# A change to a kernel

A Trainium2 kernel in Tile. Each change is traced through the code before it is run; then its result is given, and at the end why.

## The inputs

The reference program's inputs, by name, type and shape:

~~~text
x: float32 [32, 128, 2048]
cond_128: float32 [32, 128]
fside_S_0: float32 [128]
L0_cond_W0: float32 [128, 128]
L0_cond_b0: float32 [128]
L0_cond_W1: float32 [128, 128]
L0_cond_b1: float32 [128]
L0_cond_W2: float32 [128, 8]
L0_cond_b2: float32 [8]
L0_cond_weight: float32 [8, 128, 128, 1]
L0_cond_bias_k: float32 [8, 128]
L0_ffn_W: float32 [2048, 2048]
L0_ffn_bias: float32 [2048]
L0_ffn_A: float32 [16, 16, 2048]
L0_ffn_Bf: float32 [16, 2048, 16]
L0_ffn_coeffs: float32 [16]
L0_ffn_scales: float32 [16]
L1_cond_weight: float32 [128, 32, 9]
L1_cond_c_weight: float32 [128, 128]
L1_ffn_up: float32 [16, 128, 512]
L1_ffn_down: float32 [16, 512, 128]
L1_ffn_perm: int32 [2048]
~~~

## The kernel

This version passes the check below.

~~~python
from contextlib import ExitStack
import concourse.bass as bass
import concourse.tile as tile
from concourse import mybir
from concourse.masks import make_identity
from concourse._compat import with_exitstack
FP = mybir.dt.float32
I32 = mybir.dt.int32
AF = mybir.ActivationFunctionType
ALU = mybir.AluOpType
AX = mybir.AxisListType
PSUM = bass.MemoryType.PSUM
DRAM = bass.MemoryType.DRAM
P = 128
B = 32
L = 2048
QW = 512
KEXP = 8
GR = 4
GC = 32
TAPS = 9
NPH = 4
NK = 4
NM = QW // NK
NQ = QW // 2
NCH = L // P
NH = 16
MC = 4
GB = 4
NG = B // GB
GT = GB * P
SLOTS = 24
SMALLS = (
    ("cond", B), ("W0", P), ("b0", 1), ("W1", P), ("b1", 1), ("W2", KEXP), ("b2", KEXP),
    ("bias_k", KEXP), ("cw", GR * P), ("fside", GR),
)
ROUNDS = ("P1", "P2", "P6", "P7", "P5", "P3", "P4")
THIRD = ("P2", "P6", "P7", "P5", "P3")
SKIP = ()
@with_exitstack
def adaln_ffn_kernel(
    ctx: ExitStack,
    tc: tile.TileContext,
    x: bass.AP,
    xT: bass.AP,
    smalls: bass.AP,
    mixT: bass.AP,
    WT: bass.AP,
    fbias: bass.AP,
    A: bass.AP,
    BfT: bass.AP,
    coeffs: bass.AP,
    toep: bass.AP,
    ffw: bass.AP,
    perm: bass.AP,
    out: bass.AP,
):
    nc = tc.nc
    dram = ctx.enter_context(tc.tile_pool(name="dram", bufs=1, space=DRAM))
    const = ctx.enter_context(tc.tile_pool(name="const", bufs=1))
    agp = ctx.enter_context(tc.tile_pool(name="agp", bufs=2))
    big = ctx.enter_context(tc.tile_pool(name="big", bufs=SLOTS))
    psum = ctx.enter_context(tc.tile_pool(name="psum", bufs=1, space=PSUM))
    banks = [psum.tile([P, QW], FP, name=f"bank{i}", tag=f"bank{i}") for i in range(8)]
    def slot(name, shape=(P, L)):
        return big.tile(list(shape), FP, name=name, tag="s")
    def bank():
        return banks.pop(0)
    def done(*ps):
        banks.extend(ps)
    def halves(t):
        return [t[:, r * NQ : (r + 1) * NQ] for r in range(2)]
    def scratch(name, shape=(P, L)):
        return dram.tile(list(shape), FP, name=name, tag=name)
    hx_d = [scratch(f"hx_d{g}", (L, 2, GT)) for g in range(NG)]
    wb_d = {
        (kh, oh, kc): scratch(f"wb_d{kh}{oh}{kc}")
        for kh in range(2) for oh in range(2) for kc in range(4)
    }
    t2_d = {kc: scratch(f"t2_d{kc}") for kc in range(4)}
    t3_d = {kc: scratch(f"t3_d{kc}") for kc in range(4)}
    w1_d = scratch("w1_d", (1, L))
    red_d = scratch("red_d", (P, L // GC))
    tw_d = scratch("tw_d")
    te_d = scratch("te_d", (P, KEXP * P))
    ag_d = [scratch(f"ag_d{i}") for i in range(B // NCH)]
    part_d = {
        (n, g): scratch(f"{n}_d{g}")
        for n in ("s1", "s2", "s3", "p1", "u1", "u2", "u3", "c00", "c01", "c10", "c11")
        for g in range(NG)
    }
    ident = const.tile([B, B], FP, name="ident", tag="ident")
    make_identity(nc, ident)
    mix = const.tile([P, KEXP, P], FP, name="mix", tag="mix")
    att_bc = const.tile([P, B * KEXP], FP, name="att_bc", tag="att_bc")
    aggb = const.tile([P, B], FP, name="aggb", tag="aggb")
    ctxb = const.tile([P, GR, B], FP, name="ctxb", tag="ctxb")
    ctx34 = const.tile([P, GR, B], FP, name="ctx34", tag="ctx34")
    pos = const.tile([P, NH], I32, name="pos", tag="pos")
    row = const.tile([P, NH], I32, name="row", tag="row")
    orow = const.tile([P, NG, NH], I32, name="orow", tag="orow")
    wsc = const.tile([P, 2], FP, name="wsc", tag="wsc")
    cs = const.tile([P, 4], FP, name="cs", tag="cs")
    a_sb = [slot(f"a_sb{h}", (P, 2, 2, 4, P)) for h in range(2)]
    bf_sb = [slot(f"bf_sb{h}", (P, 2, 2, QW)) for h in range(2)]
    def a_load(h, k0, k1):
        for ki in range(2):
            i0 = (2 * h + ki) * QW
            nc.sync.dma_start(
                a_sb[h][:, :, ki, k0:k1].rearrange("p c k i -> p c (k i)"),
                A[:, :, i0 + k0 * P : i0 + k1 * P],
            )
    def a_scale(h, k0, k1):
        for c in range(2):
            cols = a_sb[h][:, c, :, k0:k1]
            nc.vector.tensor_scalar(cols, cols, wsc[:, c : c + 1], None, ALU.mult)
    def b_load(h, q, o0=0, n=QW):
        i0 = (2 * h + q) * QW + o0
        nc.sync.dma_start(bf_sb[h][:, :, q, o0 : o0 + n], BfT[:, :, i0 : i0 + n])
    def warm_up():
        t = slot("warm", (P, QW))
        nc.vector.memset(t, 0.0)
        pw = bank()
        for _ in range(2):
            nc.tensor.matmul(pw, lhsT=t[:, 0:P], rhs=t, start=True, stop=True)
        done(pw)
    wsum = slot("wsum", (P, 2, 2, QW))
    def w_load(kh, oh, kc):
        t = slot(f"w_{kh}{oh}{kc}", (P, 2, 2, QW))
        nc.sync.dma_start(t.rearrange("p k o c -> p (k o c)"), WT[kh, oh, kc])
        return t
    def w_store(k, t):
        nc.gpsimd.dma_start(wb_d[k], t.rearrange("p k o c -> p (k o c)"))
    def w_make(k, t, between=lambda: None):
        kh, oh, kc = k
        for oi in range(2):
            for ki in range(2):
                pw = bank()
                n = QW // 2 if k == (0, 0, 0) and oi == 0 else QW
                for o0 in range(0, QW, n):
                    for c in range(2):
                        nc.tensor.matmul(
                            pw[:, o0 : o0 + n], lhsT=a_sb[kh][:, c, ki, kc],
                            rhs=bf_sb[oh][:, c, oi, o0 : o0 + n], start=(c == 0), stop=(c == 1),
                        )
                nc.vector.tensor_tensor(t[:, ki, oi], pw, t[:, ki, oi], ALU.add)
                done(pw)
                between()
        w_store(k, t)
    def a_combine(kh, tt):
        s = slot(f"sa_{kh}", (P, 4, 4, P))
        x11, x12, x21, x22 = (a_sb[kh][:, c, ki] for ki in range(2) for c in range(2))
        tt(s[:, 0], x21, x22, ALU.add)
        tt(s[:, 1], s[:, 0], x11, ALU.subtract)
        tt(s[:, 2], x11, x21, ALU.subtract)
        tt(s[:, 3], x12, s[:, 1], ALU.subtract)
        return {
            "P1": x11, "P2": x12, "P3": s[:, 3], "P4": x22,
            "P5": s[:, 0], "P6": s[:, 1], "P7": s[:, 2],
        }
    def b_combine(oh, tt):
        t = slot(f"tb_{oh}", (P, 4, QW))
        b11, b12, b21, b22 = (bf_sb[oh][:, c, oi] for c in range(2) for oi in range(2))
        parts = [
            (t[:, 0], b12, b11), (t[:, 1], b22, t[:, 0]), (t[:, 2], b22, b12), (t[:, 3], b21, t[:, 1])
        ]
        def part():
            if parts:
                tt(*parts.pop(0), ALU.subtract)
        return part, {
            "P1": b11, "P2": b21, "P3": b22, "P4": t[:, 3],
            "P5": t[:, 0], "P6": t[:, 1], "P7": t[:, 2],
        }
    def w_make_two(ks, ts, sa, tb):
        pxs, pys, pzs = ([bank() for _ in ks] for _ in range(3))
        def product(n, ps, first, last, ki, oi):
            for (_, _, kc), p, t in zip(ks, ps, ts):
                nc.tensor.matmul(
                    p, lhsT=sa[n][:, kc], rhs=tb[n], start=first, stop=last, skip_group_check=True
                )
                nc.vector.tensor_tensor(t[:, ki, oi], p, t[:, ki, oi], ALU.add)
        product("P1", pxs, True, False, 0, 0)
        product("P2", pzs, True, True, 0, 0)
        done(*pzs)
        product("P6", pxs, False, False, 0, 1)
        product("P5", pys, True, False, 1, 1)
        product("P7", pxs, False, False, 1, 1)
        product("P3", pys, False, True, 0, 1)
        done(*pys)
        product("P4", pxs, False, True, 1, 0)
        done(*pxs)
        for k, t in zip(ks, ts):
            w_store(k, t)
    def row_sums(oh, t):
        for ki in range(2):
            nc.vector.tensor_tensor(wsum[:, oh], wsum[:, oh], t[:, ki], ALU.add)
    def inner_weights(name, ts, between=lambda kc: None):
        t1, t2, t4 = (slot(f"{name}_t{k}", (P, 4, QW)) for k in (1, 2, 4))
        tt = nc.gpsimd.tensor_tensor
        for kc, t in enumerate(ts):
            between(kc)
            b11, b12, b21, b22 = (t[:, ki, oi] for ki in range(2) for oi in range(2))
            tt(t1[:, kc], b12, b11, ALU.subtract)
            tt(t2[:, kc], b22, t1[:, kc], ALU.subtract)
            tt(t4[:, kc], b21, t2[:, kc], ALU.subtract)
        for t in ts:
            tt(t[:, 0, 1], t[:, 1, 1], t[:, 0, 1], ALU.subtract)
        return {
            "t4": t4,
            "P1": [t[:, 0, 0] for t in ts], "P2": [t[:, 1, 0] for t in ts],
            "P3": [t[:, 1, 1] for t in ts], "P7": [t[:, 0, 1] for t in ts],
            "P4": [t4[:, kc] for kc in range(4)], "P5": [t1[:, kc] for kc in range(4)],
            "P6": [t2[:, kc] for kc in range(4)],
        }
    def x_load(g, tp, kh):
        t = slot(f"xt_{g}{tp}{kh}", (P, 2, 2, QW))
        nc.sync.dma_start(t.rearrange("p k s c -> p (k s c)"), xT[g, tp, kh])
        return t
    def part_load(n, g, shape=(P, 2, 2, QW)):
        t = slot(f"{n}_{g}", shape)
        nc.sync.dma_start(t.rearrange("p k s c -> p (k s c)"), part_d[n, g])
        return t
    def part_store(n, g, t, eng=nc.gpsimd):
        eng.dma_start(part_d[n, g], t.rearrange("p k s c -> p (k s c)"))
    def pieces(out, a, b, op):
        for i in range(2):
            for j in range(2):
                nc.gpsimd.tensor_tensor(out[:, i, j], a[:, i, j], b[:, i, j], op)
    def x_loads(r, g):
        return {
            "P1": lambda: [x_load(g, 0, 0)],
            "P2": lambda: [x_load(g, 0, 1)],
            "P6": lambda: [x_load(g, 1, 0), x_load(g, 1, 1), x_load(g, 0, 0)],
            "P7": lambda: [part_load("s3", g)] if g > 1 else [x_load(g, 0, 0), x_load(g, 1, 0)],
            "P5": lambda: [part_load("s1", g)],
            "P4": lambda: [x_load(g, 1, 1)],
            "P3": lambda: [x_load(g, 0, 1), part_load("s2", g)],
        }[r]()
    def x_combine(r, g, ts):
        a = ts[0]
        tt = nc.gpsimd.tensor_tensor
        if r == "P6":
            b, c, a = ts
            pieces(b, b, c, ALU.add)
            part_store("s1", g, b, nc.scalar)
            pieces(a, b, a, ALU.subtract)
            part_store("s2", g, a, nc.scalar)
        elif len(ts) > 1:
            pieces(a, a, ts[1], ALU.subtract)
        xa[steps.index((r, g))] = a
        s = slot(f"s_{r}{g}", (P, 4, QW))
        a11, a12, a21, a22 = a[:, 0, 0], a[:, 1, 0], a[:, 0, 1], a[:, 1, 1]
        tt(s[:, 0], a21, a22, ALU.add)
        tt(s[:, 1], s[:, 0], a11, ALU.subtract)
        tt(s[:, 2], a11, a21, ALU.subtract)
        tt(s[:, 3], a12, s[:, 1], ALU.subtract)
        return {
            "P1": a11, "P2": a12, "P3": s[:, 3], "P4": a22,
            "P5": s[:, 0], "P6": s[:, 1], "P7": s[:, 2],
        }
    xa = {}
    ADDED = {
        "P1": [(None, "p1")],
        "P2": [("p1", "c00")],
        "P6": [("p1", "u1")],
        "P7": [("u1", "u2")],
        "P5": [("u1", "u3"), ("u2", "c11")],
        "P4": [("u2", "c10")],
        "P3": [("u3", "c01")],
    }
    def multiply(r, g, lhs, rhs, olds, between):
        px, py, pz = bank(), bank(), bank()
        accs = olds if olds[0] is not None else [slot(f"m_{r}{g}", (P, 2, 2, QW))]
        fresh = set()
        def add(si, oi, ps):
            for acc in accs:
                to = acc[:, si, oi]
                if olds[0] is not None or (si, oi) in fresh:
                    nc.vector.tensor_tensor(to, ps, to, ALU.add)
                else:
                    nc.scalar.copy(to, ps)
            fresh.add((si, oi))
        def product(k, ps, first, last):
            for kc in range(4):
                nc.tensor.matmul(
                    ps, lhsT=lhs[k][:, bass.ts(kc, P)], rhs=rhs[k][kc],
                    start=first and kc == 0, stop=last and kc == 3, skip_group_check=True,
                )
        product("P1", px, True, False)
        add(0, 0, px)
        between(0)
        product("P2", pz, True, True)
        add(0, 0, pz)
        done(pz)
        between(1)
        product("P6", px, False, False)
        add(0, 1, px)
        between(2)
        product("P5", py, True, False)
        add(1, 1, py)
        between(3)
        product("P7", px, False, False)
        add(1, 1, px)
        between(4)
        product("P3", py, False, True)
        add(0, 1, py)
        done(py)
        between(5)
        product("P4", px, False, True)
        add(1, 0, px)
        done(px)
        for (_, new), acc in zip(ADDED[r], accs):
            part_store(new, g, acc, nc.sync)
    def third_weights(name, rhs):
        ops, quarters = [], []
        for i, k in enumerate(("P2", "P4")):
            t = slot(f"{name}_q{i}", (P, 4, 2, NQ))
            q = {"P1": [], "P2": [], "P3": [], "P4": [], "P5": [], "P6": [], "P7": []}
            for kc in range(2):
                (r11, r12), (r21, r22) = (halves(rhs[k][2 * h + kc]) for h in range(2))
                for n, r in zip(q, (r11, r21, r22, t[:, 3, kc], t[:, 0, kc], t[:, 1, kc], t[:, 2, kc])):
                    q[n].append(r)
                if i == 0:
                    tt = nc.gpsimd.tensor_tensor
                    tt(t[:, 0, kc], r12, r11, ALU.subtract)
                    tt(t[:, 1, kc], r22, t[:, 0, kc], ALU.subtract)
                    tt(t[:, 2, kc], r22, r12, ALU.subtract)
                    tt(t[:, 3, kc], r21, t[:, 1, kc], ALU.subtract)
            quarters.append(q)
        (r11, r12), (r21, r22) = (
            [rhs["t4"][:, 2 * h : 2 * h + 2, n * NQ : (n + 1) * NQ] for n in range(2)]
            for h in range(2)
        )
        ops = [
            (t[:, 0], r12, r11), (t[:, 1], r22, t[:, 0]), (t[:, 2], r22, r12), (t[:, 3], r21, t[:, 1])
        ]
        return quarters, ops
    def in_pair(r, g):
        return r in THIRD and (r, g // 2) not in SKIP
    def third_inputs(i, eng):
        (x11, x12), (x21, x22) = (
            [xa[n][:, 1, :, h * NQ : (h + 1) * NQ] for h in range(2)] for n in (i, i + 1)
        )
        tt = eng.tensor_tensor
        t = slot(f"sq_{i}", (P, 4, 2, NQ))
        tt(t[:, 0], x21, x22, ALU.add)
        tt(t[:, 1], t[:, 0], x11, ALU.subtract)
        tt(t[:, 2], x11, x21, ALU.subtract)
        tt(t[:, 3], x12, t[:, 1], ALU.subtract)
        return {
            "P1": x11, "P2": x12, "P3": t[:, 3], "P4": x22,
            "P5": t[:, 0], "P6": t[:, 1], "P7": t[:, 2],
        }
    def multiply_third(r, g, lhs, rhs, olds, between, quarters, sq):
        px, py = bank(), bank()
        if sq:
            qx, qy, qz = bank(), bank(), bank()
            both = [held.pop(), olds]
        def add(si, oi, ps):
            for acc in olds:
                nc.vector.tensor_tensor(acc[:, si, oi], ps, acc[:, si, oi], ALU.add)
        def product(k, ps, first, last):
            for kc in range(4):
                nc.tensor.matmul(
                    ps, lhsT=lhs[k][:, bass.ts(kc, P)], rhs=rhs[k][kc],
                    start=first and kc == 0, stop=last and kc == 3, skip_group_check=True,
                )
        def quarter(k, ps, first, last, *to):
            if not sq:
                return
            for i, out in enumerate(halves(ps)):
                for kc in range(2):
                    nc.tensor.matmul(
                        out, lhsT=sq[k][:, i, bass.ts(kc, P)], rhs=quarters[i][k][kc],
                        start=first and i == 0 and kc == 0, stop=last and i == 1 and kc == 1,
                        skip_group_check=True,
                    )
            for b, h in to:
                for acc in both[b]:
                    part = acc[:, :, 0, h * NQ : (h + 1) * NQ]
                    nc.vector.tensor_tensor(
                        part, ps.rearrange("p (s n) -> p s n", s=2), part, ALU.add
                    )
        product("P1", px, True, False)
        add(0, 0, px)
        between(0)
        quarter("P1", qx if sq else None, True, False, (0, 0))
        quarter("P2", qz if sq else None, True, True, (0, 0))
        if sq:
            done(qz)
        product("P5", py, True, False)
        add(1, 1, py)
        between(1)
        quarter("P6", qx if sq else None, False, False, (0, 1))
        quarter("P5", qy if sq else None, True, False, (1, 1))
        product("P6", px, False, False)
        add(0, 1, px)
        between(2)
        quarter("P7", qx if sq else None, False, False, (1, 1))
        quarter("P3", qy if sq else None, False, True, (0, 1))
        if sq:
            done(qy)
        product("P3", py, False, True)
        add(0, 1, py)
        done(py)
        between(3)
        quarter("P4", qx if sq else None, False, True, (1, 0))
        if sq:
            done(qx)
        product("P7", px, False, True)
        add(1, 1, px)
        add(1, 0, px)
        done(px)
        between(4)
        between(5)
        if not sq:
            held.append(olds)
            return
        for b, accs in enumerate(both):
            for (_, new), acc in zip(ADDED[r], accs):
                part_store(new, g - 1 + b, acc, nc.sync)
    held = []
    def outer_weights(r, kc):
        def get(d):
            t = slot(f"wo_{r}{kc}", (P, 2, 2, QW))
            nc.sync.dma_start(t.rearrange("p k o c -> p (k o c)"), d)
            return t
        def w(kh, oh):
            return wb_d[kh, oh, kc]
        srcs = {
            "P6": [w(1, 1), w(0, 1), w(0, 0)],
            "P7": [t3_d[kc]],
            "P5": [w(0, 1), w(0, 0)],
            "P4": [w(1, 0), t2_d[kc]],
            "P3": [w(1, 1)],
        }[r]
        ts = [get(d) for d in srcs]
        def combine():
            def keep(d, t):
                nc.scalar.dma_start(d[kc], t.rearrange("p k o c -> p (k o c)"))
            if len(ts) > 1:
                pieces(ts[0], ts[0], ts[1], ALU.subtract)
            if len(ts) > 2:
                keep(t3_d, ts[0])
                pieces(ts[2], ts[0], ts[2], ALU.add)
                keep(t2_d, ts[2])
            return ts[-1 if len(ts) > 2 else 0]
        return combine
    ags = {}
    late, ins, pms, xgs, x1ts, va, vb, hts, open_ = {}, {}, {}, {}, {}, {}, {}, {}, {}
    def mixed_kernel(b, ks):
        if ks[0] == 0:
            ags[b] = agp.tile([P, P], FP, name=f"ags_{b}", tag="ag")
        ag = ags[b]
        for k in ks:
            att = att_bc[:, b * KEXP + k : b * KEXP + k + 1]
            if k == 0:
                nc.vector.tensor_scalar(ag, mix[:, 0], att, None, ALU.mult)
            else:
                nc.vector.scalar_tensor_tensor(ag, mix[:, k], att, ag, ALU.mult, ALU.add)
        if ks[-1] == KEXP - 1:
            nc.scalar.dma_start(ag_d[b // NCH][:, bass.ts(b % NCH, P)], ags.pop(b))
    def mix_loads(b):
        g, tp, s = b // GB, b % GB // 2, b % 2
        ag = agp.tile([P, P], FP, name=f"agl_{b}", tag="ag")
        nc.sync.dma_start(ag, ag_d[b // NCH][:, bass.ts(b % NCH, P)])
        u = slot(f"u_{b}", (P, NPH, QW))
        for oh in range(2):
            nc.sync.dma_start(
                u[:, 2 * oh : 2 * oh + 2].rearrange("p o c -> p (o c)"),
                part_d[f"c{tp}{oh}", g][:, s * 1024 : (s + 1) * 1024],
            )
        xt = slot(f"x_{b}", (P, NPH, QW))
        nc.sync.dma_start(xt.rearrange("p f n -> p (f n)"), x[b])
        ins[b] = u, xt, ag
    def mix_bias(b):
        xt = ins[b][1]
        for f in range(NPH):
            nc.gpsimd.tensor_tensor(xt[:, f], xt[:, f], late["fb"][:, f], ALU.add)
    def mix_begin(b):
        pms[b] = [bank() for f in range(NPH)]
        for f, pm in enumerate(pms[b]):
            nc.scalar.mul(pm, late["w1"][:, f], aggb[:, b : b + 1])
    def mix_work(b):
        u, xt, ag = ins.pop(b)
        c, j = divmod(b, 2)
        if j == 0:
            xgs[c] = [slot(f"xg_{c}_{i}", (P, 2, 2, QW)) for i in range(2)]
        for f, pm in enumerate(pms.pop(b)):
            nc.tensor.matmul(
                pm, lhsT=ag, rhs=u[:, f], start=False, stop=True, skip_group_check=True
            )
            nc.vector.tensor_tensor(xt[:, f], pm, xt[:, f], ALU.add)
            done(pm)
            for i in range(2):
                nc.sync.dma_start(
                    xgs[c][i][f * GC : (f + 1) * GC, :, j], xt[i * 2 * GC : (i + 1) * 2 * GC, f]
                )
    def store(c, o, h, t):
        g, j = c // 2, c % 2
        nc.sync.dma_start(
            hx_d[g][:, o, j * 2 * P : (j + 1) * 2 * P].rearrange(
                "(p h s) t -> p h s t", h=2, s=2 * NM // GC
            )[:, h],
            t.rearrange("p k s j r c -> p (k s) (j r c)"),
        )
    def rows_tile(name):
        return slot(name, (P, 2, NM // GC, 2, GR, GC))
    def rows(t, k, i, v):
        for r in range(2):
            nc.vector.transpose(
                t[:, k, :, :, 2 * i + r].rearrange("p s j c -> p j s c"),
                v[:, r].rearrange("p j (s c) -> p j s c", c=GC),
            )
    def residual_rows(c, j, h):
        if j == 0:
            x1ts[c, h] = rows_tile(f"x1t_{c}{h}")
        t = x1ts[c, h]
        for k in range(2):
            for i in range(2):
                n0 = (2 * h + k) * NM
                nc.vector.transpose(
                    t[:, k, :, j, 2 * i : 2 * i + 2].rearrange("p s r c -> p r s c"),
                    xgs[c][i][:, :, j, n0 : n0 + NM].rearrange("p r (s c) -> p r s c", c=GC),
                )
        if j == 1:
            store(c, 1, h, x1ts.pop((c, h)))
    def conv_inputs(c, i, part):
        xg = xgs[c][i].rearrange("p r j n -> p (r j) n")
        d = [xg[:, :, k * NM : (k + 1) * NM] for k in range(NK)]
        tt, stt = nc.vector.tensor_tensor, nc.vector.scalar_tensor_tensor
        low, high = xg[:, :, 0 : 2 * NM], xg[:, :, 2 * NM : 4 * NM]
        if i == 0 and part == 0:
            vb[c] = slot(f"vb_{c}", (P, 2, 2, 4 * NM))
        if part < 2:
            if part == 0:
                va[c, i] = slot(f"va_{c}{i}", (P, 4, 4 * NM))
            v = [va[c, i][:, q].rearrange("p (r m) -> p r m", r=4) for q in range(4)]
            oes = [
                vb[c][:, h].rearrange("p q (r m) -> p (q r m)", r=4).rearrange(
                    "p (r k m) -> p r (k m)", r=4, k=2
                )
                for h in (1 - i, i)
            ]
            (o0, e0), (o1, e1) = ((t[:, :, 0:NM], t[:, :, NM : 2 * NM]) for t in oes)
            if part == 0:
                stt(oes[0], low, -4.0, high, ALU.mult, ALU.add)
                tt(v[0], e0, o0, ALU.add)
                tt(oes[1], high, low, ALU.subtract)
                stt(v[2], o1, 2.0, e1, ALU.mult, ALU.add)
            else:
                tt(v[1], e0, o0, ALU.subtract)
                stt(v[3], o1, -2.0, e1, ALU.mult, ALU.add)
        else:
            v0, v5 = (vb[c][:, i, q].rearrange("p (r m) -> p r m", r=4) for q in range(2))
            stt(v0, d[1], -5.0, d[3], ALU.mult, ALU.add)
            stt(v5, d[2], -1.25, d[0], ALU.mult, ALU.add)
            w0, w5 = v0[:, :, 1:NM], v5[:, :, 0 : NM - 1]
            stt(w0, d[3][:, :, 0 : NM - 1], 4.0, w0, ALU.mult, ALU.add)
            stt(w5, d[0][:, :, 1:NM], 0.25, w5, ALU.mult, ALU.add)
    def conv_product(ps, k, i, v, first, last):
        for r, (out, rhs) in enumerate(zip(halves(ps), halves(v))):
            w = late["tw"][:, k - 1] if 1 <= k <= 4 else late["te"][:, k // 5]
            nc.tensor.matmul(
                out, lhsT=w[:, 2 * i + r], rhs=rhs,
                start=first and r == 0, stop=last and r == 1, skip_group_check=True,
            )
    def biased(out, ps, c, i, bias, scale):
        for r in range(2):
            for j in range(2):
                part = slice((2 * r + j) * NM, (2 * r + j + 1) * NM)
                b = 2 * c + j
                nc.scalar.activation(
                    out[:, part], ps[:, part], AF.Identity,
                    bias=bias[:, 2 * i + r, b : b + 1], scale=scale,
                )
    def conv_tile(c, i, name):
        return agp.tile([P, QW], FP, name=f"{name}_{c}{i}", tag=name, bufs=1)
    def conv_begin(c, i):
        px, py = bank(), bank()
        v = va[c, i]
        conv_product(px, 1, i, v[:, 0], True, False)
        conv_product(py, 3, i, v[:, 2], True, False)
        q, s = conv_tile(c, i, "cq"), conv_tile(c, i, "cs")
        biased(q, px, c, i, ctxb, 2.0)
        nc.scalar.mul(s, py, 2.0)
        open_[c, i] = px, py, q, s
    def conv_middle(c, i):
        px, py, q, s = open_[c, i]
        v = va[c, i]
        conv_product(px, 2, i, v[:, 1], False, False)
        conv_product(py, 4, i, v[:, 3], False, True)
        r = conv_tile(c, i, "cr")
        biased(r, py, c, i, ctxb, 2.0)
        nc.vector.tensor_tensor(q, q, px, ALU.subtract)
        nc.vector.tensor_tensor(s, s, py, ALU.subtract)
        nc.vector.tensor_tensor(v[:, 2], px, r, ALU.add)
        done(py)
        open_[c, i] = px, q, s, r
    def conv_end(c, i):
        px, q, s, r = open_.pop((c, i))
        y = va[c, i]
        pd = bank()
        conv_product(pd, 5, i, vb[c][:, i, 1], True, True)
        conv_product(px, 0, i, vb[c][:, i, 0], False, True)
        stt = nc.vector.scalar_tensor_tensor
        nc.vector.tensor_tensor(y[:, 1], q, s, ALU.add)
        stt(q, s, 4.0, q, ALU.mult, ALU.add)
        nc.vector.tensor_tensor(y[:, 3], pd, q, ALU.add)
        biased(y[:, 0], px, c, i, ctx34, 1.0)
        done(pd, px)
        stt(y[:, 0], r, 0.25, y[:, 0], ALU.mult, ALU.add)
    def conv_rows(c, i):
        if i == 0:
            hts[c] = [rows_tile(f"ht_{c}{h}") for h in range(2)]
        y = va.pop((c, i))
        for k in (1, 2, 3, 0):
            rows(hts[c][k // 2], k % 2, i, y[:, k].rearrange("p (r j m) -> p r j m", r=2, j=2))
        if i == 1:
            for h, t in enumerate(hts.pop(c)):
                store(c, 0, h, t)
    def stage(k, f):
        for c in range(B // 2):
            n = k - (8 * c - 21)
            if -2 <= n <= 9:
                f(c, n)
    def stage_first(c, n):
        if n in (-2, 1):
            mix_loads(2 * c + (n == 1))
        if n in (-1, 2):
            mix_bias(2 * c + (n == 2))
    def stage_second(c, n):
        if n in (6, 9):
            conv_middle(c, int(n == 9))
        if n in (5, 8):
            conv_inputs(c, int(n == 8), 1)
        if n in (0, 2):
            mix_begin(2 * c + n // 2)
    def stage_third(k):
        stage(k, third_products)
        stage(k, third_rest)
    def third_products(c, n):
        if n in (5, 8):
            conv_begin(c, int(n == 8))
        if n in (6, 9):
            conv_end(c, int(n == 9))
        if n in (0, 2):
            mix_work(2 * c + n // 2)
    def third_rest(c, n):
        if n in (6, 9):
            conv_rows(c, int(n == 9))
        if n == 3:
            residual_rows(c, 0, 0)
            residual_rows(c, 0, 1)
        if n in (4, 5, 7, 8):
            conv_inputs(c, int(n > 5), 2 * (n in (5, 8)))
        if n in (4, 5):
            residual_rows(c, 1, n - 4)
        if n == 8:
            xgs.pop(c)
    ws = []
    t_ring, gl_ring = [], []
    def rings():
        for i in range(3):
            t = slot(f"t_{i}", (P, 2, 2, GT))
            t_ring.extend(t[:, j] for j in range(2))
        for i in range(2):
            t = slot(f"gl_{i}", (P, MC, GT))
            gl_ring.extend(t[:, m] for m in range(MC))
    def gather(g, h, t):
        nc.gpsimd.indirect_dma_start(
            out=t.rearrange("p k t -> p (k t)"), out_offset=None,
            in_=hx_d[g].rearrange("l k t -> l (k t)"),
            in_offset=bass.IndirectOffsetOnAxis(ap=row[:, h : h + 1], axis=0),
        )
    def gather_two(k):
        for i in range(2):
            ts[k + i] = t_ring.pop(0)
            gather(*heads[k + i], ts[k + i])
    def ffn_up(g, h, t):
        gl = [gl_ring.pop(0) for m in range(MC)]
        w = ws[h // 2][:, h % 2]
        for m in range(MC):
            pu = bank()
            nc.tensor.matmul(
                pu, lhsT=w[:, m * P : (m + 1) * P], rhs=t[:, 0], start=True, stop=True
            )
            nc.scalar.activation(gl[m], pu, AF.Gelu)
            done(pu)
        return gl
    def ffn_down(g, h, gl, t):
        pd = bank()
        w = ws[h // 2][:, h % 2]
        for m in range(MC):
            nc.tensor.matmul(
                pd, lhsT=w[:, (MC + m) * P : (MC + m + 1) * P], rhs=gl[m],
                start=(m == 0), stop=(m == MC - 1),
            )
        gl_ring.extend(gl)
        nc.vector.tensor_tensor(t[:, 1], pd, t[:, 1], ALU.add)
        done(pd)
        nc.gpsimd.indirect_dma_start(
            out=out, out_offset=bass.IndirectOffsetOnAxis(ap=orow[:, g, h : h + 1], axis=0),
            in_=t[:, 1], in_offset=None,
        )
        t_ring.append(t)
    def pair(k):
        t = slot(f"ws{k}", (P, 2, 8 * P))
        nc.sync.dma_start(t.rearrange("p h w -> p (h w)"), ffw[k])
        ws.append(t)
    def late_loads():
        late["tw"] = slot("tw_l", (P, 4, GR, P))
        nc.sync.dma_start(late["tw"].rearrange("p k r c -> p (k r c)"), tw_d)
        late["w1"] = slot("w1", (P, NPH, QW))
        nc.sync.dma_start(late["w1"].rearrange("p f n -> p (f n)"), w1_d.to_broadcast([P, L]))
        late["fb"] = slot("fb", (P, NPH, QW))
        nc.sync.dma_start(
            late["fb"].rearrange("p f n -> p (f n)"), fbias.to_broadcast([P, L])
        )
    def small():
        sm = slot("small")
        used = [0]
        def take(rows, cols):
            used[0] += cols
            return sm[0:rows, used[0] - cols : used[0]]
        cond_s, w0, b0s, w1, b1s, w2, b2s, bk, cw, fb = (take(P, n) for _, n in SMALLS)
        nc.scalar.dma_start(sm[:, 0 : used[0]], smalls)
        nc.scalar.dma_start(pos, perm)
        nc.scalar.dma_start(mix, mixT)
        h0, h1 = take(P, B), take(P, B)
        lg, ex, att = (take(B, KEXP) for _ in range(3))
        mx, su, rs = (take(B, 1) for _ in range(3))
        adiag = take(B, B * KEXP)
        ones = take(P, P)
        nc.gpsimd.memset(ones, 1.0)
        yield
        p0 = bank()
        nc.tensor.matmul(p0[:, :B], lhsT=w0, rhs=cond_s, start=True, stop=True)
        nc.scalar.activation(h0, p0[:, :B], AF.Gelu, bias=b0s)
        done(p0)
        yield
        p1 = bank()
        nc.tensor.matmul(p1[:, :B], lhsT=w1, rhs=h0, start=True, stop=True)
        nc.scalar.activation(h1, p1[:, :B], AF.Gelu, bias=b1s)
        done(p1)
        yield
        p2 = bank()
        nc.tensor.matmul(p2[:B, :KEXP], lhsT=h1, rhs=w2, start=True, stop=True)
        nc.vector.tensor_tensor(lg, p2[:B, :KEXP], b2s[0:B], ALU.add)
        done(p2)
        nc.vector.tensor_reduce(mx, lg, AX.X, ALU.max)
        nc.vector.tensor_scalar(lg, lg, mx, None, ALU.subtract)
        nc.scalar.activation(ex, lg, AF.Exp)
        nc.vector.tensor_reduce(su, ex, AX.X, ALU.add)
        nc.vector.reciprocal(rs, su)
        nc.vector.tensor_scalar(att, ex, rs, None, ALU.mult)
        nc.vector.tensor_tensor(
            adiag.rearrange("b (c k) -> b c k", k=KEXP),
            ident.unsqueeze(2).to_broadcast([B, B, KEXP]),
            att.unsqueeze(1).to_broadcast([B, B, KEXP]),
            ALU.mult,
        )
        yield
        p3 = bank()
        nc.tensor.matmul(p3[:, : B * KEXP], lhsT=ones[0:B], rhs=adiag, start=True, stop=True)
        nc.vector.tensor_copy(att_bc, p3[:, : B * KEXP])
        done(p3)
        ab = att_bc.rearrange("p (b k) -> p b k", k=KEXP)
        nc.vector.tensor_scalar(aggb, ab[:, :, 0], bk[:, 0:1], None, ALU.mult)
        for k in range(1, KEXP):
            nc.vector.scalar_tensor_tensor(
                aggb, ab[:, :, k], bk[:, k : k + 1], aggb, ALU.mult, ALU.add
            )
        for r in range(GR):
            p4 = bank()
            nc.tensor.matmul(
                p4[:, :B], lhsT=cw[:, r * P : (r + 1) * P], rhs=cond_s, start=True, stop=True
            )
            nc.vector.tensor_scalar(ctxb[:, r], p4[:, :B], fb[:, r : r + 1], None, ALU.add)
            done(p4)
        nc.vector.tensor_scalar(ctx34, ctxb, 0.75, None, ALU.mult)
        nc.vector.tensor_scalar(row, pos, 3, 9, ALU.bitwise_and, ALU.logical_shift_left)
        nc.vector.tensor_scalar(
            orow[:, 0], pos, 0x1FC, None, ALU.bitwise_and
        )
        nc.vector.tensor_scalar(orow[:, 1], pos, 9, None, ALU.logical_shift_right)
        nc.vector.tensor_tensor(row, row, orow[:, 0], ALU.add)
        nc.vector.tensor_tensor(row, row, orow[:, 1], ALU.add)
        for g in range(NG):
            nc.vector.tensor_scalar(orow[:, g], pos, g * L, None, ALU.add)
        yield
        while len(made) < 16:
            yield
        wsq = slot("wsq", (P, NPH, 16, GC))
        red, four = take(P, 4 * 16), take(GC, 4 * 4 * 16)
        col, line = take(GC, 4 * 16), take(GC, 4 * 16)
        for o in range(NPH):
            nc.vector.transpose(wsq[:, o].rearrange("p j c -> p (j c)"), wsum[:, o // 2, o % 2])
            nc.vector.tensor_reduce(red[:, o * 16 : (o + 1) * 16], wsq[:, o], AX.X, ALU.add)
        yield
        nc.scalar.dma_start(red_d, red)
        yield
        nc.scalar.dma_start(
            four.rearrange("c (g j) -> c g j", g=4), red_d.rearrange("(g c) j -> c g j", g=4)
        )
        yield
        nc.vector.tensor_reduce(col, four.rearrange("c (g j) -> c j g", g=4), AX.X, ALU.add)
        nc.vector.transpose(line, col)
        yield
        nc.scalar.dma_start(
            w1_d.rearrange("u (h j c) -> (u j) h c", h=2, c=GC),
            line.rearrange("j (h c) -> j h c", c=GC),
        )
        yield
        tw, t1 = slot("tw", (P, 4, GR, P)), slot("t1", (P, 4, GR, P))
        nc.sync.dma_start(t1[:, 0:3], toep)
        yield
        yield
        T0, T1, T2 = (t1[:, i] for i in range(3))
        stt = nc.vector.scalar_tensor_tensor
        nc.vector.tensor_tensor(tw[:, 1], T0, T2, ALU.add)
        nc.scalar.mul(tw[:, 1], tw[:, 1], -1 / 6)
        yield
        stt(tw[:, 0], T1, -1 / 6, tw[:, 1], ALU.mult, ALU.add)
        stt(tw[:, 1], T1, 1 / 6, tw[:, 1], ALU.mult, ALU.add)
        yield
        stt(tw[:, 3], T2, 4.0, T0, ALU.mult, ALU.add)
        nc.scalar.mul(tw[:, 3], tw[:, 3], 1 / 12)
        yield
        stt(tw[:, 2], T1, 1 / 6, tw[:, 3], ALU.mult, ALU.add)
        stt(tw[:, 3], T1, -1 / 6, tw[:, 3], ALU.mult, ALU.add)
        nc.sync.dma_start(tw_d, tw.rearrange("p k r c -> p (k r c)"))
        yield
        nc.scalar.mul(T0, T0, 0.25)
        nc.scalar.mul(T1, T2, 4.0)
        nc.sync.dma_start(te_d, t1[:, 0:2].rearrange("p k r c -> p (k r c)"))
        yield
    ctx.enter_context(tc.manual_schedule())
    made = []
    blocks = [
        (kh, oh, kc) for kh, oh in ((0, 0), (0, 1), (1, 1), (1, 0)) for kc in range(4)
    ]
    steps = [(r, g) for r in ROUNDS for g in range(NG)]
    warm_up()
    nc.sync.dma_start(cs, coeffs)
    nc.vector.tensor_tensor(wsc, cs[:, 0:2], cs[:, 2:4], ALU.mult)
    a_load(0, 0, 1)
    a_scale(0, 0, 1)
    b_load(0, 0, 0, QW // 2)
    b_load(0, 0, QW // 2, QW // 2)
    b_load(0, 1)
    a_load(0, 1, 4)
    a_scale(0, 1, 4)
    wt = {k: w_load(*k) for k in blocks[0:2]}
    xs = {0: [x_load(0, 0, 0)]}
    for k in blocks[2:4]:
        wt[k] = w_load(*k)
    for q in range(2):
        b_load(1, q)
    for k in blocks[4:6]:
        wt[k] = w_load(*k)
    nc.gpsimd.memset(wsum, 0.0)
    lhs, sa, tb = {}, {}, {}
    sa[0] = a_combine(0, nc.gpsimd.tensor_tensor)
    first = [wt.pop(k) for k in blocks[0:4]]
    part, tb[1] = b_combine(1, nc.vector.tensor_tensor)
    def make_first(kc):
        t = first[kc]
        if kc == 3:
            w_make(blocks[kc], t, part)
        else:
            w_make(blocks[kc], t)
        made.append(blocks[kc])
        if kc == 2:
            lhs[0] = x_combine(*steps[0], xs.pop(0))
        nc.gpsimd.tensor_tensor(wsum[:, 0, 1], wsum[:, 0, 1], t[:, 0, 1], ALU.add)
    rhs = inner_weights("P1", first, make_first)
    a_load(1, 0, 4)
    unsummed, unsummed_first = [], list(first)
    olds = {}
    chain = small()
    nxt, waiting, ts = {}, {}, {}
    heads = [(g, h) for g in range(NG) for h in range(NH)]
    def olds_load(i):
        r, g = steps[i]
        olds[i] = [old and part_load(old, g) for old, _ in ADDED[r]]
    for i, (r, g) in enumerate(steps):
        ri = i // NG
        last_round = ri + 1 == len(ROUNDS)
        if i + 1 < len(steps):
            if i + 1 not in xs:
                xs[i + 1] = x_loads(*steps[i + 1])
            if not last_round:
                lhs[i + 1] = x_combine(*steps[i + 1], xs.pop(i + 1))
                if r in THIRD and g == 0:
                    quarters, quarter_ops = third_weights(r, rhs)
                if in_pair(r, g) and g % 2 == 0 and g > 0 and r != "P6":
                    sq = third_inputs(i, nc.gpsimd)
        if i == 0:
            olds_load(0)
        if i + 1 < len(steps) and not last_round:
            olds_load(i + 1)
        ahead = i + 2 < len(steps) and ri > 0 and not last_round
        if ahead and steps[i + 2][0] != "P6":
            xs[i + 2] = x_loads(*steps[i + 2])
        if g == NG - (1 if ri else 2) and ri < len(ROUNDS) - 1:
            nxt = inner_weights(ROUNDS[ri + 1], [nxt[kc] for kc in range(4)])
        if ri == 0:
            ks = blocks[4 + 2 * g : 6 + 2 * g]
            if ks:
                two = [wt.pop(k) for k in ks]
                w_make_two(ks, two, sa[ks[0][0]], tb[ks[0][1]])
                made.extend(ks)
                if g == 1:
                    a_scale(1, 0, 4)
                    sa[1] = a_combine(1, nc.gpsimd.tensor_tensor)
                if g == 3:
                    part, tb[0] = b_combine(0, nc.gpsimd.tensor_tensor)
                    for _ in range(4):
                        part()
                for k, t in zip(ks, two):
                    unsummed.append((k[1], t))
                    if k[:2] == (1, 0):
                        nxt[k[2]] = t
        elif ri + 1 < len(ROUNDS):
            for k, combine in waiting.items():
                nxt[k] = combine()
            waiting = {}
            if 2 <= g < 6:
                waiting[g - 2] = outer_weights(ROUNDS[ri + 1], g - 2)
        if last_round and g == 0:
            late_loads()
        if last_round and g == 2:
            late["te"] = mix.rearrange("p (k r) c -> p k r c", k=2)
            nc.sync.dma_start(mix.rearrange("p k c -> p (k c)"), te_d)
        k0 = 3 * (g - NG)
        if last_round:
            stage(k0, stage_first)
        def between(j):
            b = (ri - 1) * (NG - 2) + g + 1 if ri > 0 else g - (NG - 2)
            if (g in range(1, NG - 1) if ri > 0 else g >= NG - 2) and b < B and j < KEXP // 2:
                mixed_kernel(b, (2 * j, 2 * j + 1))
            if ri == 0 and j == 2:
                for k in blocks[6 + 2 * g : 8 + 2 * g]:
                    wt[k] = w_load(*k)
            if r in THIRD and j < 4 and quarter_ops:
                nc.vector.tensor_tensor(*quarter_ops.pop(0), ALU.subtract)
            if j == 3 and ahead and steps[i + 2][0] == "P6":
                xs[i + 2] = x_loads(*steps[i + 2])
            if ri == 0 and j in (1, 3) and unsummed:
                row_sums(*unsummed.pop())
            if ri == 0 and j == 5 and unsummed_first:
                t = unsummed_first.pop(0)
                tt = nc.vector.tensor_tensor
                tt(wsum[:, 0, 0], wsum[:, 0, 0], t[:, 0, 0], ALU.add)
                tt(wsum[:, 0], wsum[:, 0], t[:, 1], ALU.add)
            if last_round:
                if j == 3 and i + 1 < len(steps):
                    lhs[i + 1] = x_combine(*steps[i + 1], xs.pop(i + 1))
                    olds_load(i + 1)
                if j in (2, 4):
                    stage(k0 + j // 2, stage_first)
                if j % 2:
                    stage_third(k0 + j // 2)
                else:
                    stage(k0 + j // 2, stage_second)
        if ri == 0 and g > 1:
            other = x_load(g, 1, 0)
        if in_pair(r, g):
            multiply_third(
                r, g, lhs.pop(i), rhs, olds.pop(i), between, quarters, sq if g % 2 else None
            )
        else:
            multiply(r, g, lhs.pop(i), rhs, olds.pop(i), between)
        if ri == 0 and g > 1:
            pieces(other, xa[i], other, ALU.subtract)
            part_store("s3", g, other)
        xa.pop(i - 1, None)
        if in_pair(r, g) and g % 2 == 0 and (g == 0 or r == "P6"):
            sq = third_inputs(i, nc.vector)
        next(chain, None)
        if i > 5:
            next(chain, None)
        if last_round and g >= 6:
            pair(g - 6)
        if last_round and g == 7:
            rings()
            gather_two(0)
        if g == NG - 1 and ri + 1 < len(ROUNDS):
            rhs = nxt
            nxt = {}
    before = None
    for k, (g, h) in enumerate(heads):
        if k % 2 == 0 and k + 2 < len(heads):
            gather_two(k + 2)
        stage(k, stage_first)
        if k % 2 == 0 and k // 2 + 2 < NH // 2:
            pair(k // 2 + 2)
        t = ts.pop(k)
        gl = ffn_up(g, h, t)
        stage(k, stage_second)
        if before is not None:
            ffn_down(*before)
        stage_third(k)
        before = (g, h, gl, t)
    ffn_down(*before)
def kernel(**inputs):
    import numpy as np
    import concourse.bacc as bacc
    from concourse.bass_utils import run_bass_kernel_spmd
    a = {k: np.asarray(v) for k, v in inputs.items()}
    order = np.arange(L).reshape(NM, NK, NPH).transpose(2, 1, 0).ravel()
    chan = np.arange(P).reshape(2, 2, GC).transpose(0, 2, 1).ravel()
    cw = a["L1_cond_weight"].reshape(GR, GC, GC, TAPS)
    toep = np.zeros((NPH, GC, 3, GR, NPH, GC), cw.dtype)
    for i in range(NPH):
        for j in range(NPH):
            for s in range(3):
                k = NPH * (s - 1) + i - j + TAPS // 2
                if 0 <= k < TAPS:
                    toep[i, :, s, :, j, :] = cw[:, :, :, k].transpose(2, 0, 1)
    WT = a["L0_ffn_W"].T[:, order].reshape(2, 2, 4, P, 2, 2, QW)
    xT = a["x"].reshape(NG, 2, 2, P, 2, 2, 4, P)
    down = a["L1_ffn_down"].reshape(NH, MC, P, P).transpose(0, 2, 1, 3).reshape(NH, P, MC * P)
    ffw = np.concatenate([a["L1_ffn_up"], down], axis=2)
    cw1 = a["L1_cond_c_weight"].T.reshape(P, GR, 1, GC)
    smalls = {
        "cond": a["cond_128"].T,
        "W0": a["L0_cond_W0"],
        "b0": a["L0_cond_b0"],
        "W1": a["L0_cond_W1"],
        "b1": a["L0_cond_b1"],
        "W2": a["L0_cond_W2"],
        "b2": np.tile(a["L0_cond_b2"], (P, 1)),
        "bias_k": a["L0_cond_bias_k"].T[chan],
        "cw": np.tile(cw1, (1, 1, NPH, 1)),
        "fside": np.tile(a["fside_S_0"].reshape(GR, GC).T, (NPH, 1)),
    }
    laid = {
        "x": a["x"][:, chan][:, :, order],
        "xT": xT.transpose(0, 1, 4, 7, 5, 2, 6, 3).reshape(NG, 2, 2, P, L),
        "smalls": np.concatenate([smalls[n].reshape(P, w) for n, w in SMALLS], axis=1),
        "mixT": a["L0_cond_weight"][..., 0].transpose(2, 0, 1)[:, :, chan],
        "WT": WT.transpose(0, 4, 2, 3, 1, 5, 6).reshape(2, 2, 4, P, L),
        "fbias": a["L0_ffn_bias"].reshape(1, L)[:, order],
        "A": a["L0_ffn_A"].reshape(2, P, L).transpose(1, 0, 2),
        "BfT": a["L0_ffn_Bf"].transpose(0, 2, 1).reshape(2, P, L).transpose(1, 0, 2)[:, :, order],
        "coeffs": np.concatenate(
            [np.repeat(a[f"L0_ffn_{n}"], 16).reshape(2, P).T for n in ("coeffs", "scales")], axis=1
        ),
        "toep": toep.reshape(P, 3, GR, P),
        "ffw": ffw.reshape(NH // 2, 2, P, 8 * P).transpose(0, 2, 1, 3).reshape(NH // 2, P, L),
        "perm": a["L1_ffn_perm"].reshape(NH, P).T,
    }
    nc = bacc.Bacc("TRN2", target_bir_lowering=False, num_devices=1)
    arrays, args = {}, []
    for name, v in laid.items():
        v = np.ascontiguousarray(v)
        arrays[f"in_{name}"] = v
        args.append(
            nc.dram_tensor(f"in_{name}", v.shape, mybir.dt.from_np(v.dtype), kind="ExternalInput").ap()
        )
    args.append(nc.dram_tensor("out_0", (NG * L, GT), FP, kind="ExternalOutput").ap())
    with tile.TileContext(nc) as tc:
        adaln_ffn_kernel(tc, *args)
    r = run_bass_kernel_spmd(nc, [arrays], core_ids=[0])
    o = r.results[0]["out_0"].reshape(NG, L, GB, P)
    return np.ascontiguousarray(o.transpose(0, 2, 3, 1)).reshape(B, P, L)
~~~

## The check

Each version is built for the chip and then run in the instruction-level simulator with its race detector on. The run must end, and the outputs must be finite and agree with the reference within bounds. A version can fail by a data race, a semaphore race, a deadlock, NaN or inf, wrong values, a read of memory that it has not written, or a refusal by the build. The simulator fills memory that was never written with NaN and refuses most reads of bytes that still belong to an earlier tile. Tile gives a tile its slot at its first write; tiles of one tag take their slots in the order in which the code first writes them, while other ready work may be reordered; a deadlock over slots is found when the kernel is built. The race detector takes semaphore waits and drains, with what follows from them, as order. Queue order serves between TensorE's matmuls and transposes, except in the row-tile case below; on another engine it does not order a compute instruction's write after an earlier compute instruction's read, whatever the distance. It also counts as data races, when nothing orders them, two engines on one PSUM bank and 32-partition quadrant, reads included; two matmuls from different row tiles of one tiling mode into one bank and quadrant; and two Pool instructions in which different Q7 cores both read or both write the same 16 partitions, the cores being counted from each operand's start partition. A wait on an engine's compute instruction covers its earlier compute instructions. Most reads of SBUF or PSUM bytes last written under another tensor's name are refused, padding included.

## Change 1, to the kernel above

~~~diff
--- before.py
+++ after.py
@@ -36,7 +36,7 @@
 )
 ROUNDS = ("P1", "P2", "P6", "P7", "P5", "P3", "P4")
 THIRD = ("P2", "P6", "P7", "P5", "P3")
-SKIP = ()
+SKIP = (("P2", 3), ("P6", 3), ("P5", 3))
 @with_exitstack
 def adaln_ffn_kernel(
     ctx: ExitStack,
@@ -86,7 +86,7 @@
     ag_d = [scratch(f"ag_d{i}") for i in range(B // NCH)]
     part_d = {
         (n, g): scratch(f"{n}_d{g}")
-        for n in ("s1", "s2", "s3", "p1", "u1", "u2", "u3", "c00", "c01", "c10", "c11")
+        for n in ("s1", "s2", "s3", "c00", "c01", "c10", "c11")
         for g in range(NG)
     }
     ident = const.tile([B, B], FP, name="ident", tag="ident")
@@ -259,27 +259,39 @@
             "P5": s[:, 0], "P6": s[:, 1], "P7": s[:, 2],
         }
     xa = {}
-    ADDED = {
-        "P1": [(None, "p1")],
-        "P2": [("p1", "c00")],
-        "P6": [("p1", "u1")],
-        "P7": [("u1", "u2")],
-        "P5": [("u1", "u3"), ("u2", "c11")],
-        "P4": [("u2", "c10")],
-        "P3": [("u3", "c01")],
+    SUMS = {
+        "P1": (None, ("c00", "c01"), None),
+        "P2": (None, ("c00",), ALU.add),
+        "P6": (None, ("c01",), ALU.add),
+        "P7": ("c01", ("c11", "c10"), None),
+        "P5": (None, ("c01", "c11"), ALU.add),
+        "P3": (None, ("c01",), ALU.add),
+        "P4": (None, ("c10",), ALU.add),
     }
-    def multiply(r, g, lhs, rhs, olds, between):
+    def sum_store(r, g, acc):
+        for n in SUMS[r][1]:
+            if SUMS[r][2]:
+                nc.gpsimd.dma_start(
+                    part_d[n, g], acc.rearrange("p k s c -> p (k s c)"), accum_op=SUMS[r][2]
+                )
+            else:
+                part_store(n, g, acc, nc.sync)
+    def put(acc, fresh, si, oi, ps):
+        to = acc[:, si, oi]
+        if (si, oi) in fresh:
+            nc.vector.tensor_tensor(to, ps, to, ALU.add)
+        else:
+            nc.scalar.copy(to, ps)
+            fresh.update([(si, oi), (si, oi, 0), (si, oi, 1)])
+    def begin(r, g, old):
+        if old is not None:
+            return old, {(si, oi, *h) for si in range(2) for oi in range(2) for h in ((), (0,), (1,))}
+        return slot(f"m_{r}{g}", (P, 2, 2, QW)), set()
+    def multiply(r, g, lhs, rhs, acc, between):
         px, py, pz = bank(), bank(), bank()
-        accs = olds if olds[0] is not None else [slot(f"m_{r}{g}", (P, 2, 2, QW))]
-        fresh = set()
+        acc, fresh = acc
         def add(si, oi, ps):
-            for acc in accs:
-                to = acc[:, si, oi]
-                if olds[0] is not None or (si, oi) in fresh:
-                    nc.vector.tensor_tensor(to, ps, to, ALU.add)
-                else:
-                    nc.scalar.copy(to, ps)
-            fresh.add((si, oi))
+            put(acc, fresh, si, oi, ps)
         def product(k, ps, first, last):
             for kc in range(4):
                 nc.tensor.matmul(
@@ -309,8 +321,7 @@
         product("P4", px, False, True)
         add(1, 0, px)
         done(px)
-        for (_, new), acc in zip(ADDED[r], accs):
-            part_store(new, g, acc, nc.sync)
+        stores.append((r, g, acc))
     def third_weights(name, rhs):
         ops, quarters = [], []
         for i, k in enumerate(("P2", "P4")):
@@ -351,14 +362,14 @@
             "P1": x11, "P2": x12, "P3": t[:, 3], "P4": x22,
             "P5": t[:, 0], "P6": t[:, 1], "P7": t[:, 2],
         }
-    def multiply_third(r, g, lhs, rhs, olds, between, quarters, sq):
+    def multiply_third(r, g, lhs, rhs, acc, between, quarters, sq):
         px, py = bank(), bank()
+        acc, fresh = acc
         if sq:
             qx, qy, qz = bank(), bank(), bank()
-            both = [held.pop(), olds]
+            both = [held.pop(), (acc, fresh)]
         def add(si, oi, ps):
-            for acc in olds:
-                nc.vector.tensor_tensor(acc[:, si, oi], ps, acc[:, si, oi], ALU.add)
+            put(acc, fresh, si, oi, ps)
         def product(k, ps, first, last):
             for kc in range(4):
                 nc.tensor.matmul(
@@ -376,11 +387,22 @@
                         skip_group_check=True,
                     )
             for b, h in to:
-                for acc in both[b]:
-                    part = acc[:, :, 0, h * NQ : (h + 1) * NQ]
+                acc, fresh = both[b]
+                part = acc[:, :, 0, h * NQ : (h + 1) * NQ]
+                new = [si for si in range(2) if (si, 0, h) not in fresh]
+                if not new:
                     nc.vector.tensor_tensor(
                         part, ps.rearrange("p (s n) -> p s n", s=2), part, ALU.add
                     )
+                    continue
+                for si, p in enumerate(halves(ps)):
+                    if si in new:
+                        nc.scalar.copy(part[:, si], p)
+                        fresh.add((si, 0, h))
+                    else:
+                        nc.vector.tensor_tensor(part[:, si], p, part[:, si], ALU.add)
+                if {(1, 0, 0), (1, 0, 1)} <= fresh:
+                    fresh.add((1, 0))
         product("P1", px, True, False)
         add(0, 0, px)
         between(0)
@@ -414,12 +436,11 @@
         between(4)
         between(5)
         if not sq:
-            held.append(olds)
+            held.append((acc, fresh))
             return
-        for b, accs in enumerate(both):
-            for (_, new), acc in zip(ADDED[r], accs):
-                part_store(new, g - 1 + b, acc, nc.sync)
-    held = []
+        for b, (acc, _) in enumerate(both):
+            stores.append((r, g - 1 + b, acc))
+    held, stores = [], []
     def outer_weights(r, kc):
         def get(d):
             t = slot(f"wo_{r}{kc}", (P, 2, 2, QW))
@@ -877,16 +898,21 @@
     rhs = inner_weights("P1", first, make_first)
     a_load(1, 0, 4)
     unsummed, unsummed_first = [], list(first)
-    olds = {}
+    olds, sums = {}, {}
     chain = small()
     nxt, waiting, ts = {}, {}, {}
     heads = [(g, h) for g in range(NG) for h in range(NH)]
     def olds_load(i):
         r, g = steps[i]
-        olds[i] = [old and part_load(old, g) for old, _ in ADDED[r]]
+        olds[i] = SUMS[r][0] and part_load(SUMS[r][0], g)
+    def sum_begin(i):
+        sums[i] = begin(*steps[i], olds.pop(i))
     for i, (r, g) in enumerate(steps):
         ri = i // NG
         last_round = ri + 1 == len(ROUNDS)
+        if i == 0:
+            olds_load(0)
+        sum_begin(i)
         if i + 1 < len(steps):
             if i + 1 not in xs:
                 xs[i + 1] = x_loads(*steps[i + 1])
@@ -896,8 +922,6 @@
                     quarters, quarter_ops = third_weights(r, rhs)
                 if in_pair(r, g) and g % 2 == 0 and g > 0 and r != "P6":
                     sq = third_inputs(i, nc.gpsimd)
-        if i == 0:
-            olds_load(0)
         if i + 1 < len(steps) and not last_round:
             olds_load(i + 1)
         ahead = i + 2 < len(steps) and ri > 0 and not last_round
@@ -968,16 +992,19 @@
             other = x_load(g, 1, 0)
         if in_pair(r, g):
             multiply_third(
-                r, g, lhs.pop(i), rhs, olds.pop(i), between, quarters, sq if g % 2 else None
+                r, g, lhs.pop(i), rhs, sums.pop(i), between, quarters, sq if g % 2 else None
             )
         else:
-            multiply(r, g, lhs.pop(i), rhs, olds.pop(i), between)
+            multiply(r, g, lhs.pop(i), rhs, sums.pop(i), between)
         if ri == 0 and g > 1:
             pieces(other, xa[i], other, ALU.subtract)
             part_store("s3", g, other)
         xa.pop(i - 1, None)
         if in_pair(r, g) and g % 2 == 0 and (g == 0 or r == "P6"):
             sq = third_inputs(i, nc.vector)
+        for what in stores:
+            sum_store(*what)
+        stores.clear()
         next(chain, None)
         if i > 5:
             next(chain, None)
~~~

### Trace

1. Hunks in order.
- `SKIP` gains ("P2",3), ("P6",3), ("P5",3): groups 6 and 7 of those rounds leave `in_pair` and go through `multiply`.
- `part_d` loses p1, u1, u2, u3.
- `ADDED` becomes `SUMS`. New: `sum_store` (gpsimd DMA with `accum_op` into `part_d`), `put`, `begin`. `multiply` takes one `acc`, a fresh `m_` slot (tag "s") or a loaded one.
- `multiply` and `multiply_third` append to `stores` instead of storing.
- `quarter` copies from PSUM on ScalarE where a half is new and adds otherwise.
- `olds_load` loads only `SUMS[r][0]`. `sum_begin(i)` runs at the top of each step. Stores are emitted after `third_inputs`.

2. Algebra. Old targets: c00=P1+P2, u1=P1+P6, u2=u1+P7, c11=u2+P5, u3=u1+P5, c01=u3+P3, c10=u2+P4. New, in order P1,P2,P6,P7,P5,P3,P4:
- P1 stores c00 and c01.
- P2 adds into c00; P6 adds into c01, giving u1.
- P7 loads c01 and stores u2 to c11 and c10.
- P5 adds into c01 and c11; P3 into c01; P4 into c10.

All four sums match. The P7 load of group g (`olds_load(i+1)` at step 15+g) comes after P6's store of g. For g=0 that store is at the end of step 17, since P6 occupies steps 16..23. Correction: P7 is steps 24..31, so its load is at step 23+g. P6's stores are at steps 17, 19, 21 (pairs), 22 and 23. c01 of group 7 is stored at step 23 and loaded at step 30, so code order holds for every group.

3. `fresh` for an even member of a pair (fresh acc, `sq` None). The adds in order are (0,0) copy, (1,1) copy, (0,1) copy, then `add(0, 1, py)` and `add(1, 1, px)` add and `add(1, 0, px)` copies, marking (1,0,0) and (1,0,1). All four regions are written. In the odd step, `quarter("P1",...,(0,0))` finds `new` empty for `both[0]` and adds. The first touch is an overwrite everywhere, which equals the old sum with a zero base.

4. `fresh` for the odd member.
- `add(0,0)` copies and marks (0,0,0) and (0,0,1).
- `quarter("P5", ..., (1,1))` takes b=1, h=1 with new=[1]. si=0 adds into `acc[:,0,0,256:512]`, already written. si=1 copies into `acc[:,1,0,256:512]`.
- `quarter("P7", ..., (1,1))` adds over both halves, both written.
- `quarter("P4", ..., (1,0))` has new=[1] and copies `acc[:,1,0,0:256]`. Both halves are now in `fresh`, so `fresh.add((1, 0))` runs.
- The final `add(1, 0, px)` therefore adds instead of overwriting.

`acc, fresh = both[b]` inside `quarter` binds locals, so `add` keeps the outer pair. The set object is shared, so the update is seen. For P7, `begin` returns the full set and everything adds. No unwritten read and no lost term.

5. Two engines on one bank. Is ScalarE reading one half of `qy` or `qx` while VectorE reads the other? The Trainium skill, PSUM — Partial Sum Buffer, says any two engines on one bank and quadrant collide, reads included, even on disjoint columns. The same pairing occurs in `add(1, 1, px)` (VectorE) followed by `add(1, 0, px)` (ScalarE copy). Each bank is one tile, `psum.tile([P, QW], ..., tag=f"bank{i}")`. Tile tracks overlap per bank within a tensor and serialises same-bank pairs of engines, so these get waits. Shapes: `part[:, si]` and each half are both [128, 256] fp32.

6. `SKIP`. P2 g=6 runs `multiply` with `rhs` and `lhs`, which hold all seven keys. `held` is empty after g=5 and is not popped. `third_inputs` is guarded by `in_pair`. `quarter_ops` is emptied at g=0 (j<4, four ops), before the quarters are used at g=1. Banks: `multiply` takes 3 and `multiply_third` 5 of 8, as before. `between(j)` still runs for j=0..5 on both paths.

7. Accumulating DMA. The Trainium skill, DMA: Bandwidth & Descriptors, ties accumulate to GpSimd, and `nc.gpsimd.dma_start` satisfies that. Source and destination are both fp32, [128, 2048], contiguous, each element named once. The page warns that an accumulate beside another access to the same bytes loses writes unless the earlier DMA's semaphore is awaited. Each `part_d[n, g]` is a pool tile, so Tile records write-after-write, write-after-read and read-after-write edges:
- P1 sync store, then P2 or P6 accumulate.
- P7 load of c01, then P5 accumulate.
- P3 accumulate, then `mix_loads`.

Every destination was first written under its own name by a plain store. The Trainium skill does not say whether `accum_op` is the builder's spelling, and the builder is not printed.

8. Last round, deferred stores against `mix_loads`. k0=3(g−8) and n=k−(8c−21).
- b=0 loads at c=0, n=−2, k=−23, during g=0 (`stage(k0 + j // 2, stage_first)`, j=2). It reads `c00` and `c01` of group 0, complete since P2 and P3.
- b=2 (tp=1, needs `c10` of group 0): c=1, n=−2, k=−15, g=3. P4 g=0 was stored at the end of step 48.
- b=6: c=3, k=1, after the round.
- b=4 (group 1, tp=0): k=−7, g=5.

No `c10` read precedes its accumulate in code order. P3's last pair is stored at step 47.

9. Slots in tag "s" (24). An `m_` tile takes its slot at the first copy. A loaded `old` took its slot one step earlier.
- Before, a paired P5 step held two accumulators of the held step, two current and two prefetched: 6. Now it holds 2, plus those awaiting their store DMA.
- P4 drops the prefetched `old` and keeps one.
- P1 keeps one, released after two stores rather than one. At g>1 those stores follow `pieces(other,...)` and `part_store("s3")` but precede any new slot write.
- In even paired P6 steps `third_inputs(i, nc.vector)` allocates before stores, but `stores` is empty there.

Release now waits on a gpsimd-queue DMA. At step end it is queued behind `x_combine(i+1)` and `outer_weights` combines emitted earlier, whose slots were first written before it. It sits ahead of `x_combine(i+2)`. In the last round, `x_combine(i+1)` at j=3 precedes the store and needs its `s_` slot while `m_` is live. The old code held `old(i)` and `old(i+1)` at that point, so demand is one lower. No cycle appears.

10. Weighing. The sums, first-write bookkeeping and code order all close, and slot demand falls. No fault is certain on the printed lines. The remaining possibilities are a builder refusal of the accumulating DMA or an unseen slot cycle. The riskiest new access is the accumulate into `part_d["c01", g]` in P5 after P7's load. It is closed by `olds_load(i + 1)` preceding `sum_store(*what)` on the same tracked DRAM tile. The forecast is a pass.

Verdict before the run: it passes the check (chance of passing: 77 in 100).

### Result

The version passed the check.

## Why change 1 passed

A near version deadlocked:

~~~text
DeadlockException: Deadlock detected!
Tile m_P67_2265 (needed by I-2304, InstTensorCopy from kernel.py::284) is waiting for a slot of tag 's' of pool 'big' (bufs=24); all of that tag's slots are held by P6_q0_1728, P6_q1_1737, P6_t2_1623, P6_t4_1624, P7_t1_2281, P7_t2_2282, P7_t4_2283, c01_0_2275, m_P66_2204, s_P67_2215, s_P70_2270, sq_22_2260, wo_P60_1234, wo_P61_1299, wo_P62_1406, wo_P63_1466, wo_P70_1892, wo_P71_1957, wo_P72_2056, wo_P73_2121, xt_000_2220, xt_100_2277, xt_110_2279, xt_700_2188.
If the tiles on a line above must be live at the same time, raise bufs= for their tag or give some of them another tag.
  line 1091, in kernel: with tile.TileContext(nc) as tc:
~~~

From that version to this one:

~~~diff
--- before.py
+++ after.py
@@ -37,5 +37,5 @@
 ROUNDS = ("P1", "P2", "P6", "P7", "P5", "P3", "P4")
 THIRD = ("P2", "P6", "P7", "P5", "P3")
-SKIP = ()
+SKIP = (("P2", 3), ("P6", 3), ("P5", 3))
 @with_exitstack
 def adaln_ffn_kernel(
~~~

The sums, the `fresh` bookkeeping and the accumulating stores held; the tight place was the 24 slots of tag 's'. `SKIP = (("P2", 3), ("P6", 3), ("P5", 3))` keeps it right. The rule comes from the message: a first write waits while all `bufs=24` slots are held, and the build finds the cycle.

With `SKIP = ()`, step 23 (P6, group 7) runs `multiply_third` with `sq`. The 24 holders listed are 8 `wo_` tiles, 5 `_t` tiles, 2 `P6_q` tiles, 4 `xt_` tiles, 2 `s_` tiles, `c01_0`, `m_P66` and `sq_22`. `m_P67` is fresh and would be the 25th.

No holder can leave. `m_P66` is popped from `held` for the quarter products and is stored only after them; the listed weights and inputs still serve this step or later ones (`xt_100` and `xt_110` are for step 25); the copy in `put` stands before the uses that remain.

In the first kernel the odd step's accumulator came from `part_load` one step earlier, before `inner_weights` wrote its three tiles. The change moves that first write behind them. With `SKIP`, `in_pair` is false for groups 6 and 7 of P6, so `sq_22` is never made and `m_P66` is stored at the end of step 22, which frees room.

The message names only P6. Whether the P2 and P5 entries are needed is not run, and the accumulating DMA on the chip is not run.

The trace in hindsight. The outcome was reached without the real cause. Step 9 decided it but never counted step 23, where `inner_weights` adds three tiles before `m_P67` is first written. Step 6 checked `SKIP` for keys, `held`, guards and banks, but not for slots; step 10's "slot demand falls" missed that the pass depends on it.

False steps:
- Step 2: "at step 15+g" is false, and the trace corrects it itself: the load is at step 23+g. The rest of the step holds.
- Step 9: "The old code held `old(i)` and `old(i+1)` at that point" is false at the first write of the `s_` tile: at j=3 the old code calls `olds_load(i + 1)` after `x_combine`, so demand there is equal, not one lower. "Release now waits on a gpsimd-queue DMA" is false for P1 and P7, whose stores go through `nc.sync`.

None of these changes the outcome. Step 7 rested on unprinted builder lines for `accum_op`; the pass settles that for build and simulator.

To carry over. When a change replaces a prefetched accumulator with a fresh tile first written inside the step, list the live tiles of that tag at the fullest step, here the last group of a round where the next round's weights are also made. Check whether an accompanying constant such as `SKIP` is what keeps the count within `bufs`.
